# Rescheduling side work around the attention-to-batch-norm boundary: pad clearing, weight means, power-of-two scales and warm-up matmuls

A Trainium2 kernel in raw Bass, reviewed for correctness before it was run.

## The reference

~~~python
import numpy as np
import jax
import jax.numpy as jnp
def _softmax(x, axis=-1):
    return jax.nn.softmax(x, axis=axis)
def _gelu(x):
    return jax.nn.gelu(x, approximate=True)
def _silu(x):
    return jax.nn.silu(x)
def _sigmoid(x):
    return jax.nn.sigmoid(x)
def _layernorm(x, axis=-1, eps=1e-05):
    m = jnp.mean(x, axis=axis, keepdims=True)
    v = jnp.var(x, axis=axis, keepdims=True)
    return (x - m) / jnp.sqrt(v + eps)
def _scatter_add(tgt, idx, src, axis=0):
    return tgt.at[idx].add(src)
def _segment_sum(src, seg, n):
    return jax.ops.segment_sum(src, seg, n)
kernel_name = 'mk_conv_seq_d4_conv_nchw256_r4_f172ab'
def setup_inputs(seed: int=0):
    np.random.seed(seed)
    _w = jnp.asarray
    def _rec_inputs():
        import jax
        import jax.numpy as jnp
        _gk = jax.random.key(seed)
        x = 7.22e-05 + 1 * jax.random.normal(jax.random.fold_in(_gk, 1), (8, 64, 16, 16), jnp.float32)
        return x
    x = _rec_inputs()
    def _L0_conv_setup():
        import jax, jax.numpy as jnp
        import numpy as np
        key = jax.random.key(seed)
        ks = jax.random.split(key, 6)
        B, C, W, H = (8, 64, 16, 16)
        Cq, Cv = (C // 8, C // 2)
        x = jax.random.normal(ks[0], (B, C, W, H), dtype=jnp.float32)
        Wq = jax.random.normal(ks[1], (Cq, C), dtype=jnp.float32) / np.sqrt(C)
        Wk = jax.random.normal(ks[2], (Cq, C), dtype=jnp.float32) / np.sqrt(C)
        Wv = jax.random.normal(ks[3], (Cv, C), dtype=jnp.float32) / np.sqrt(C)
        Wo = jax.random.normal(ks[4], (C, Cv), dtype=jnp.float32) / np.sqrt(Cv)
        gamma = jax.random.normal(ks[5], (1,), dtype=jnp.float32) * 0.1
        return {'x': x, 'Wq': Wq, 'bq': jnp.zeros((Cq,), jnp.float32), 'Wk': Wk, 'bk': jnp.zeros((Cq,), jnp.float32), 'Wv': Wv, 'bv': jnp.zeros((Cv,), jnp.float32), 'Wo': Wo, 'bo': jnp.zeros((C,), jnp.float32), 'gamma': gamma}
    _L0_conv_all = _L0_conv_setup()
    _L0_conv_in = {k: v for k, v in _L0_conv_all.items() if k in ('Wq', 'bq', 'Wk', 'bk', 'Wv', 'bv', 'Wo', 'bo', 'gamma')}
    del _L0_conv_all
    def _L1_conv_setup():
        import jax, jax.numpy as jnp
        import numpy as np
        TEMPERATURE = 1.0
        key = jax.random.key(seed)
        ks = jax.random.split(key, 7)
        B, C, H, W = (4, 64, 16, 16)
        Cqk = C // 8
        s = 0.02
        return {'x': jax.random.normal(ks[0], (B, C, H, W), dtype=jnp.float32), 'Wq': jax.random.normal(ks[1], (Cqk, C), dtype=jnp.float32) * s, 'bq': jax.random.normal(ks[2], (Cqk,), dtype=jnp.float32) * s, 'Wk': jax.random.normal(ks[3], (Cqk, C), dtype=jnp.float32) * s, 'bk': jax.random.normal(ks[4], (Cqk,), dtype=jnp.float32) * s, 'Wv': jax.random.normal(ks[5], (C, C), dtype=jnp.float32) * s, 'bv': jax.random.normal(ks[6], (C,), dtype=jnp.float32) * s}
    _L1_conv_all = _L1_conv_setup()
    _L1_conv_in = {k: v for k, v in _L1_conv_all.items() if k in ('Wq', 'bq', 'Wk', 'bk', 'Wv', 'bv')}
    del _L1_conv_all
    def _L2_conv_setup():
        import jax, jax.numpy as jnp
        import numpy as np
        EPS = 1e-05
        def batch_norm(x, gamma, beta):
            mean = jnp.mean(x, axis=(0, 2, 3), keepdims=True)
            var = jnp.mean((x - mean) ** 2, axis=(0, 2, 3), keepdims=True)
            xhat = (x - mean) * jax.lax.rsqrt(var + EPS)
            return xhat * gamma[None, :, None, None] + beta[None, :, None, None]
        def quantize_w1bit(w):
            E = jax.lax.stop_gradient(jnp.mean(jnp.abs(w)))
            wq = E * jnp.sign(w)
            return w + jax.lax.stop_gradient(wq - w)
        def conv3x3(x, w):
            return jax.lax.conv_general_dilated(x, w, window_strides=(1, 1), padding=((1, 1), (1, 1)), dimension_numbers=('NCHW', 'OIHW', 'NCHW'))
        key = jax.random.key(seed)
        ks = jax.random.split(key, 3)
        B, Cin, Cout, H, W = (32, 64, 64, 56, 56)
        return {'x': jax.random.normal(ks[0], (B, Cin, H, W), jnp.float32), 'gamma0': jnp.ones((Cin,), jnp.float32), 'beta0': jnp.zeros((Cin,), jnp.float32), 'w0': jax.random.normal(ks[1], (Cout, Cin, 3, 3), jnp.float32) * 0.05, 'gamma1': jnp.ones((Cout,), jnp.float32), 'beta1': jnp.zeros((Cout,), jnp.float32), 'w1': jax.random.normal(ks[2], (Cout, Cout, 3, 3), jnp.float32) * 0.05}
    _L2_conv_all = _L2_conv_setup()
    _L2_conv_in = {k: v for k, v in _L2_conv_all.items() if k in ('gamma0', 'beta0', 'w0', 'gamma1', 'beta1', 'w1')}
    del _L2_conv_all
    def _L3_conv_setup():
        import jax, jax.numpy as jnp
        import numpy as np
        EPS = 1e-05
        key = jax.random.key(seed)
        k1, k2, k3 = jax.random.split(key, 3)
        B, C, H, W = (32, 64, 56, 56)
        Cq = C // 4
        x = jax.random.normal(k1, (B, C, H, W), jnp.float32)
        weight = jnp.eye(4, dtype=jnp.float32)[:, :, None] + 0.1 * jax.random.normal(k2, (4, 4, Cq), jnp.float32)
        bias = 0.1 * jax.random.normal(k3, (4, Cq), jnp.float32)
        return {'x': x, 'weight': weight, 'bias': bias}
    _L3_conv_all = _L3_conv_setup()
    _L3_conv_in = {k: v for k, v in _L3_conv_all.items() if k in ('weight', 'bias')}
    del _L3_conv_all
    return {'x': x, 'L0_conv_Wq': _L0_conv_in['Wq'], 'L0_conv_bq': _L0_conv_in['bq'], 'L0_conv_Wk': _L0_conv_in['Wk'], 'L0_conv_bk': _L0_conv_in['bk'], 'L0_conv_Wv': _L0_conv_in['Wv'], 'L0_conv_bv': _L0_conv_in['bv'], 'L0_conv_Wo': _L0_conv_in['Wo'], 'L0_conv_bo': _L0_conv_in['bo'], 'L0_conv_gamma': _L0_conv_in['gamma'], 'L1_conv_Wq': _L1_conv_in['Wq'], 'L1_conv_bq': _L1_conv_in['bq'], 'L1_conv_Wk': _L1_conv_in['Wk'], 'L1_conv_bk': _L1_conv_in['bk'], 'L1_conv_Wv': _L1_conv_in['Wv'], 'L1_conv_bv': _L1_conv_in['bv'], 'L2_conv_gamma0': _L2_conv_in['gamma0'], 'L2_conv_beta0': _L2_conv_in['beta0'], 'L2_conv_w0': _L2_conv_in['w0'], 'L2_conv_gamma1': _L2_conv_in['gamma1'], 'L2_conv_beta1': _L2_conv_in['beta1'], 'L2_conv_w1': _L2_conv_in['w1'], 'L3_conv_weight': _L3_conv_in['weight'], 'L3_conv_bias': _L3_conv_in['bias']}
def reference(x, L0_conv_Wq, L0_conv_bq, L0_conv_Wk, L0_conv_bk, L0_conv_Wv, L0_conv_bv, L0_conv_Wo, L0_conv_bo, L0_conv_gamma, L1_conv_Wq, L1_conv_bq, L1_conv_Wk, L1_conv_bk, L1_conv_Wv, L1_conv_bv, L2_conv_gamma0, L2_conv_beta0, L2_conv_w0, L2_conv_gamma1, L2_conv_beta1, L2_conv_w1, L3_conv_weight, L3_conv_bias):
    import jax
    import jax.numpy as jnp
    def _L0_conv_ref(x, Wq, bq, Wk, bk, Wv, bv, Wo, bo, gamma):
        import jax, jax.numpy as jnp
        import numpy as np
        B, C, W, H = x.shape
        N = W * H
        xf = x.reshape(B, C, N)
        q = jnp.einsum('oc,bcn->bno', Wq, xf) + bq
        k = jnp.einsum('oc,bcn->bon', Wk, xf) + bk[:, None]
        v = jnp.einsum('oc,bcn->bon', Wv, xf) + bv[:, None]
        energy = jnp.einsum('bno,bom->bnm', q, k)
        attn = jax.nn.softmax(energy, axis=-1)
        out = jnp.einsum('bcj,bij->bci', v, attn)
        out = jnp.einsum('oc,bcn->bon', Wo, out) + bo[:, None]
        out = out.reshape(B, C, W, H)
        return gamma * out + x
    def _L1_conv_ref(x, Wq, bq, Wk, bk, Wv, bv):
        import jax, jax.numpy as jnp
        import numpy as np
        TEMPERATURE = 1.0
        B, C, H, W = x.shape
        N = H * W
        xf = x.reshape(B, C, N)
        q = jnp.einsum('oc,bcn->bno', Wq, xf) + bq
        k = jnp.einsum('oc,bcn->bon', Wk, xf) + bk[:, None]
        attn = jax.nn.softmax(jnp.einsum('bno,bom->bnm', q, k), axis=-1)
        v = jnp.einsum('oc,bcn->bon', Wv, xf) + bv[:, None]
        out = jnp.einsum('bcn,bmn->bcm', v, attn).reshape(B, C, H, W)
        return x + out * TEMPERATURE
    def _L2_conv_ref(x, gamma0, beta0, w0, gamma1, beta1, w1):
        import jax, jax.numpy as jnp
        import numpy as np
        EPS = 1e-05
        def batch_norm(x, gamma, beta):
            mean = jnp.mean(x, axis=(0, 2, 3), keepdims=True)
            var = jnp.mean((x - mean) ** 2, axis=(0, 2, 3), keepdims=True)
            xhat = (x - mean) * jax.lax.rsqrt(var + EPS)
            return xhat * gamma[None, :, None, None] + beta[None, :, None, None]
        def quantize_w1bit(w):
            E = jax.lax.stop_gradient(jnp.mean(jnp.abs(w)))
            wq = E * jnp.sign(w)
            return w + jax.lax.stop_gradient(wq - w)
        def conv3x3(x, w):
            return jax.lax.conv_general_dilated(x, w, window_strides=(1, 1), padding=((1, 1), (1, 1)), dimension_numbers=('NCHW', 'OIHW', 'NCHW'))
        out = jax.nn.relu(batch_norm(x, gamma0, beta0))
        shortcut = x
        out = conv3x3(out, quantize_w1bit(w0))
        out = jax.nn.relu(batch_norm(out, gamma1, beta1))
        out = conv3x3(out, quantize_w1bit(w1))
        return out + shortcut
    def _L3_conv_ref(x, weight, bias):
        import jax, jax.numpy as jnp
        import numpy as np
        EPS = 1e-05
        B, C, H, W = x.shape
        Cq = C // 4
        N = B * H * W
        xq = jnp.transpose(x.reshape(B, 4, Cq, H, W), (1, 0, 2, 3, 4))
        mean = xq.mean(axis=(1, 3, 4))
        xc = xq - mean[:, None, :, None, None]
        perm = jnp.transpose(xc, (2, 0, 1, 3, 4)).reshape(Cq, 4, N)
        cov = jnp.einsum('cqn,cpn->cqp', perm, perm) / N
        A = cov + EPS * jnp.eye(4, dtype=x.dtype)
        L = jnp.linalg.cholesky(A)
        U = jnp.swapaxes(L, -1, -2)
        z = jax.scipy.linalg.solve_triangular(U, perm, lower=False)
        z = jnp.transpose(z.reshape(Cq, 4, B, H, W), (1, 2, 0, 3, 4))
        out = jnp.einsum('pqc,qbchw->pbchw', weight, z) + bias[:, None, :, None, None]
        return jnp.transpose(out, (1, 0, 2, 3, 4)).reshape(B, C, H, W)
    def _gn(v, G=32, eps=1e-05):
        B_, C_, H_, W_ = v.shape
        g = v.reshape(B_, G, C_ // G, H_, W_)
        m = jnp.mean(g, axis=(2, 3, 4), keepdims=True)
        s = jnp.var(g, axis=(2, 3, 4), keepdims=True)
        return ((g - m) / jnp.sqrt(s + eps)).reshape(v.shape)
    def _ln_c(v, eps=1e-06):
        m = jnp.mean(v, axis=1, keepdims=True)
        s = jnp.var(v, axis=1, keepdims=True)
        return (v - m) / jnp.sqrt(s + eps)
    def _ln_t(v, eps=1e-05):
        m = jnp.mean(v, axis=-1, keepdims=True)
        s = jnp.var(v, axis=-1, keepdims=True)
        return (v - m) / jnp.sqrt(s + eps)
    def _to_tokens(v):
        B_, C_, H_, W_ = v.shape
        return v.reshape(B_, C_, H_ * W_).transpose(0, 2, 1)
    def _from_tokens(t, like):
        B_, C_, H_, W_ = like.shape
        return t.transpose(0, 2, 1).reshape(B_, C_, H_, W_)
    x = _L0_conv_ref(x, L0_conv_Wq, L0_conv_bq, L0_conv_Wk, L0_conv_bk, L0_conv_Wv, L0_conv_bv, L0_conv_Wo, L0_conv_bo, L0_conv_gamma)
    x = _L1_conv_ref(x, L1_conv_Wq, L1_conv_bq, L1_conv_Wk, L1_conv_bk, L1_conv_Wv, L1_conv_bv)
    x = _L2_conv_ref(x, L2_conv_gamma0, L2_conv_beta0, L2_conv_w0, L2_conv_gamma1, L2_conv_beta1, L2_conv_w1)
    x = _L3_conv_ref(x, L3_conv_weight, L3_conv_bias)
    return x
_drawn_inputs = setup_inputs
def setup_inputs(seed=0):
    import zlib
    import numpy as np
    out = dict(_drawn_inputs(seed))
    spreads = {'L0_conv_bq': (0.0, 0.8),
     'L0_conv_bk': (0.0, 0.8),
     'L0_conv_bv': (0.0, 0.8),
     'L0_conv_bo': (0.0, 0.8),
     'L2_conv_gamma0': (1.0, 0.2),
     'L2_conv_beta0': (0.0, 0.1),
     'L2_conv_gamma1': (1.0, 0.2),
     'L2_conv_beta1': (0.0, 0.1)}
    factors = {'L1_conv_Wq': 8.0,
     'L1_conv_bq': 8.0,
     'L1_conv_Wk': 8.0,
     'L1_conv_bk': 8.0,
     'L1_conv_Wv': 4.996,
     'L1_conv_bv': 8.0}
    for name, (base, spread) in spreads.items():
        noise = np.random.default_rng([zlib.crc32(name.encode()), seed]).standard_normal(out[name].shape)
        drawn = base * np.exp(spread * noise) if base else spread * noise
        out[name] = jnp.asarray(drawn.astype(out[name].dtype))
    for name, factor in factors.items():
        out[name] = (out[name] * factor).astype(out[name].dtype)
    return out
~~~

## The kernel before

This version passed the check below.

Parts that the change does not touch are left out, as marked.

~~~python
from contextlib import ExitStack
import concourse.bass as bass
import numpy as np
from concourse import mybir
F32 = mybir.dt.float32
F16 = mybir.dt.float16
BF16 = mybir.dt.bfloat16
U32 = mybir.dt.uint32
ALU = mybir.AluOpType
ACT = mybir.ActivationFunctionType
AX = mybir.AxisListType
P = 128
B, C, H, W = 8, 64, 16, 16
G = 2
PAIRS = B // G
N = H * W
CH = N // P
FREE = PAIRS * N
LAYERS = 2
ITERS = LAYERS * PAIRS
CQ = C // 8
CV = C // 2
PARTS = ((0, 0), (0, 1), (1, 0), (1, 1), (0, 2), (2, 0), (1, 2), (2, 1))
SPLIT = 3
BLOCK = 32
PART_ROWS = (0, 64, 96)
MAX_ROW, LN_ROW = 0, 32
TAPS = 9
WP = W + 2
HALF = 512
Q = 4
CJ = C // Q
NTOT = B * N
BN_EPS = 1e-5
M2 = 2
WARM = (4, 13, 2, 9, 3, 15)
WARM_START = 6
E_SQUARE_MIN = 1e-37
FP16_ROOM = 128.0
(P_BQK0, P_BQK1, P_GAMMA, P_BO, P_BV0, P_BV1, P_BNG0, P_BNB0, P_BNG1, P_BNB1,
 P_BIAS3, P_BK_FIRST) = range(12)
P_W3 = 12
P_COLS = P_W3 + Q * Q
K_ID = 0
K_MH = K_ID + P
K_FIRST = K_MH + 1
K_AVG = K_FIRST
K_DIF = K_AVG + P
K_REP = K_DIF + P
K_ONES = K_REP + P
K_MASKJ = K_ONES + P
K_HOT = K_MASKJ + C
K_EXPO = K_HOT + Q
K_EPSN = K_EXPO + Q
K_OWN = K_EPSN + Q * Q
K_COLS = K_OWN + G * P
A_P0, A_V0, A_O0, A_P1, A_V1 = (P * n for n in range(5))
A_COLS = 5 * P
# ... lines 59 to 88 left out
def build(nc, x, attn_w, params, consts, select, conv_w, out):
    with ExitStack() as ctx:
        def sb(name, shape, dt=F32):
            return ctx.enter_context(nc.sbuf_tensor(name, shape, dt))
        def sem(name):
            return ctx.enter_context(nc.semaphore(name))
# ... lines 95 to 147 left out
        hot01 = [sb(f"hot01{n}", [P, Q]) for n in range(2)]
        tt = sb("tt", [P, Q, 2 * Q])
        upd = sb("upd", [P, Q, 2 * Q])
        inv = sb("inv", [P, Q - 1])
# ... lines 152 to 155 left out
        res = sb("res", [P, PAIRS, N])
        banks = [ctx.enter_context(nc.psum_tensor(f"bank{n}", [P, HALF], F32)) for n in range(8)]
        pb_rep, pb_v, pb_pv = banks[0], banks[1], banks[3]
        pb_rows = pb_v[:, N:2 * N]
        pb_s, pb_t = [banks[n] for n in (2, 4, 5)], banks[6:8]
        pb_conv = [[banks[n] for n in ns] for ns in ((0, 1, 4, 5), (6, 7, 2, 0))]
        pb_small = banks[3]
        pb_e = banks[5]
        pb_yt = banks[4:6]
        pb_gram = banks[1]
        pb_out = pb_conv[1]
        pb_warm = banks[6]
        pb_mean = banks[4]
        R_COL = 64
        pb_taps = banks[2][:, N:N + C]
        pb_pivot = banks[1][:, N:N + 1]
        pb_bias = banks[4]
        pb_means = banks[2]
        x_in = [sem(f"x_in{n}") for n in range(PAIRS)]
        p0_in, vo0_in, aw1_in = sem("p0_in"), sem("vo0_in"), sem("aw1_in")
        prm_in, id_in, half_in, kst_in = sem("prm_in"), sem("id_in"), sem("half_in"), sem("kst_in")
        cw_in = [sem(f"cw_in{n}") for n in range(2)]
        pads_set = sem("pads_set")
        wv0_mm, wv0_set, const0_set = sem("wv0_mm"), sem("wv0_set"), sem("const0_set")
        gbo_set = sem("gbo_set")
# ... lines 181 to 185 left out
        s_mm, max_out = sem("s_mm"), sem("max_out")
        total_out, ln_out, shift_out = sem("total_out"), sem("ln_out"), sem("shift_out")
        max1_out, max2_out, ln1_out = sem("max1_out"), sem("max2_out"), sem("ln1_out")
        rows_mm, rows_out = sem("rows_mm"), sem("rows_out")
        shift_set, ones16_set = sem("shift_set"), sem("ones16_set")
        pow2_out = sem("pow2_out")
        t_mm, exp_out = sem("t_mm"), sem("exp_out")
        pv_mm, x_out = sem("pv_mm"), sem("x_out")
        dve_step, w3_set = sem("dve_step"), sem("w3_set")
        sign_out, taps_out = sem("sign_out"), sem("taps_out")
        wabs_out, e_mm = sem("wabs_out"), sem("e_mm")
# ... lines 197 to 220 left out
        block = ctx.enter_context(nc.Block())
        def x_of(i):
            lay, b = divmod(i, PAIRS)
            return xs[lay][:, b * N:(b + 1) * N]
        def wait_x(eng, i):
            if i < PAIRS:
                eng.wait_ge(x_in[i], 16)
            else:
                eng.wait_ge(x_out, i - PAIRS + 1)
        def mixed(i):
            return pb_pv[:, 0:N] if i < ITERS - 1 else pb_rep[:, 0:N]
# ... lines 232 to 251 left out
        def _(sp):
            sp.dma_start(xs[0][:, quarter(0)], x[:, quarter(0)]).then_inc(x_in[0], 16)
            sp.dma_start(prm[:], params).then_inc(prm_in, 16)
            sp.dma_start(half[:], select).then_inc(half_in, 16)
            for b in range(2, PAIRS):
# ... lines 257 to 259 left out
            for n in range(2):
                sp.dma_start(cw[n][:], conv_w[n].rearrange("p (t c) -> p t c", t=TAPS)).then_inc(cw_in[n], 16)
            sp.dma_start(kst[:, K_FIRST:], consts[:, K_FIRST:]).then_inc(kst_in, 16)
            for k in range(2):
                sp.wait_ge(res_act, k + 1)
                sp.wait_ge(res_dve, k + 1)
                sp.dma_start(out[:, 2 * k * N:2 * (k + 1) * N].rearrange("p (a n) -> p a n", a=2),
                             res[:, 2 * k:2 * (k + 1)]).then_inc(stored, 16)
            sp.wait_ge(stored, 16 * 2)
        @block.gpsimd
        def _(pool):
            zeroed = [t[:].rearrange("p b r w -> p (b r w)").bitcast(U32) for t in conv_in[0] + conv_in[1]]
            nc.gpsimd.memset(shift[:], 0.0).then_inc(shift_set, 1)
            nc.gpsimd.memset(ones16[:], 1.0).then_inc(ones16_set, 1)
            pool.wait_ge(ones16_set, 1)
            for g in range(G):
                nc.gpsimd.memset(ones16[g * C + LN_ROW:(g + 1) * C], -1.0).then_inc(ones16_set, 1)
                pool.wait_ge(ones16_set, 2 + g)
            nc.gpsimd.memset(zeroed[0], 0).then_inc(pads_set, 1)
            def later_parts(i):
                pool.wait_ge(part0_out, i + 1)
                if i >= 2:
                    pool.wait_ge(part2_out, i - 1)
                some = cut[PART_ROWS[1]:P, i]
                nc.gpsimd.tensor_tensor(some, some, tops(some), ALU.subtract).then_inc(part1_out, 1)
                pool.wait_ge(part1_out, i)
                some = cut[PART_ROWS[2]:P, i]
                nc.gpsimd.tensor_tensor(some, some, tops(some), ALU.subtract).then_inc(part2_out, 1)
            def max_parts(i):
                pool.wait_ge(max_out, 2 * i + 2)
                if i >= 2:
                    pool.wait_ge(rows_mm, i - 1)
                nc.gpsimd.tensor_tensor(shifts_of(i, MAX_ROW + 1), shifts_of(i, MAX_ROW), shift_tops(i, MAX_ROW),
                                        ALU.subtract).then_inc(max1_out, 1)
                pool.wait_ge(max1_out, i + 1)
                nc.gpsimd.tensor_tensor(shifts_of(i, MAX_ROW + 2), shifts_of(i, MAX_ROW + 1),
                                        shift_tops(i, MAX_ROW + 1), ALU.subtract).then_inc(max2_out, 1)
            def ln_parts(i):
                pool.wait_ge(ln_out, i + 1)
                if i >= 2:
                    pool.wait_ge(rows_mm, i - 1)
                nc.gpsimd.tensor_tensor(shifts_of(i, LN_ROW + 1), shifts_of(i, LN_ROW), shift_tops(i, LN_ROW),
                                        ALU.subtract).then_inc(ln1_out, 1)
                pool.wait_ge(ln1_out, i + 1)
                nc.gpsimd.tensor_tensor(shifts_of(i, LN_ROW + 2), shifts_of(i, LN_ROW + 1),
                                        shift_tops(i, LN_ROW + 1), ALU.subtract).then_inc(shift_out, 1)
            pool.wait_ge(pads_set, 1)
            later_parts(1)
            pool.wait_ge(part2_out, 1)
            max_parts(0)
            ln_parts(0)
            pool.wait_ge(shift_out, 1)
            later_parts(2)
            pool.wait_ge(part2_out, 2)
            max_parts(1)
            ln_parts(1)
            pool.wait_ge(shift_out, 2)
            later_parts(3)
            pool.wait_ge(part2_out, 3)
            max_parts(2)
            for i in range(1, ITERS - 1):
                if i == ITERS - 2:
                    pool.wait_ge(prm_in, 16)
                    pool.wait_ge(x_out, PAIRS)
                    nc.gpsimd.tensor_scalar(base[:], x_of(ITERS - 1), prm[:, P_BV1:P_BV1 + 1], 1.0,
                                            ALU.add, ALU.mult).then_inc(base_out, 1)
                    pool.wait_ge(base_out, 1)
                ln_parts(i + 1)
                pool.wait_ge(shift_out, i + 2)
                if PAIRS <= i + 3 < ITERS:
                    later_parts(i + 3)
                    pool.wait_ge(part2_out, i + 3)
                if i + 2 < ITERS:
                    max_parts(i + 2)
                if i < len(zeroed):
                    pool.wait_ge(max2_out, i + 3)
                    nc.gpsimd.memset(zeroed[i], 0).then_inc(pads_set, 1)
                    pool.wait_ge(pads_set, i + 1)
            pool.wait_ge(id_in, 16)
            mh = kst[:, K_MH:K_MH + 1]
            for n in range(2):
                pool.wait_ge(sign_out, n + 1)
                pool.wait_ge(pow2_out, n + 1)
                nc.gpsimd.tensor_scalar(taps[n][:], sign[n][:], bn_t[n][:, 2:3], 1.0,
                                        ALU.mult, ALU.mult).then_inc(taps_out, 1)
            for n in range(2):
                pool.wait_ge(var_out, n + 1)
                if n == 1:
                    pool.wait_ge(lo1_out, PAIRS - 1)
                nc.gpsimd.tensor_tensor(rstd[n][:], mv[n][:, 1:2], mh, ALU.pow).then_inc(rstd_out, 1)
                pool.wait_ge(rstd_out, n + 1)
                pool.wait_ge(z0_out, n + 1)
                nc.gpsimd.tensor_tensor(bn_s[n][:], bn_t[n][:, 4:5], rstd[n][:], ALU.mult).then_inc(scale_out, 1)
                pool.wait_ge(scale_out, n + 1)
                nc.gpsimd.tensor_tensor(bn_b[n][:], mv[n][:, 0:1], bn_s[n][:], ALU.mult).then_inc(shift_part, 1)
                pool.wait_ge(shift_part, n + 1)
                nc.gpsimd.tensor_tensor(bn_b[n][:], bn_t[n][:, 5:6], bn_b[n][:], ALU.subtract).then_inc(shift0_set, 1)
                pool.wait_ge(shift0_set, n + 1)
                for q in range(1, PAIRS):
# ... lines 359 to 361 left out
                    else:
                        pool.wait_ge(hi1_out, n * (PAIRS - 2) + q - 1)
                    nc.gpsimd.tensor_tensor(padded(conv_in[n][1], lanes(0), q), img(act32[lanes(1), quarter(q)]),
                                            padded(conv_in[n][1], lanes(1), q), ALU.subtract).then_inc(lo1_out, 1)
            pool.wait_ge(lo1_out, 2 * (PAIRS - 1))
            expo = [kst[:, K_EXPO + q:K_EXPO + q + 1] for q in range(Q)]
            pivot = tt[:].rearrange("p i r -> p (i r)")[:, ::2 * Q + 1]
            pool.wait_ge(pivot_out, 1)
            nc.gpsimd.tensor_tensor(root[:], pivot[:, 0:2], kst[:, K_EXPO:K_EXPO + 2], ALU.pow).then_inc(root_out, 1)
            pool.wait_ge(root_out, 1)
            pool.wait_ge(pivot_out, 2)
            nc.gpsimd.tensor_tensor(root2[:], pivot[:, 2:3], expo[2], ALU.pow).then_inc(root2_out, 1)
            pool.wait_ge(root2_out, 1)
            pool.wait_ge(pivot_out, 3)
            nc.gpsimd.tensor_tensor(piv[:], pivot[:, 3:4], expo[3], ALU.pow).then_inc(piv_out, 1)
        @block.scalar
        def _(act):
# ... lines 379 to 381 left out
            nc.scalar.preload_act_table_set("natural_log_exp_and_others")
            act.wait_ge(prm_in, 16)
            def value_weights():
                nc.scalar.activation(gbo[:], prm[:, P_BO:P_BO + 1], ACT.Identity,
                                     scale=prm[:, P_GAMMA:P_GAMMA + 1]).then_inc(gbo_set, 1)
                act.wait_ge(wv0_mm, 1)
                nc.scalar.activation(wv0[:], pb_e[:, 0:P], ACT.Identity,
                                     scale=prm[:, P_GAMMA:P_GAMMA + 1]).then_inc(wv0_set, 1)
                act.wait_ge(gbo_set, 1)
                nc.scalar.activation(const0[:], pb_e[:, P:P + 1], ACT.Identity, scale=prm[:, P_GAMMA:P_GAMMA + 1],
                                     bias=gbo[:]).then_inc(const0_set, 1)
            def totals(i, g):
                act.wait_ge(max_out, 2 * i + g + 1)
                for t in range(CH):
                    n = g * CH + t
                    part = pb_s[(2 * i + g) % 3][:, t * N:(t + 1) * N]
                    nc.scalar.activation(part, part, ACT.Exp,
                                         bias=shift[:, i % 2, t, g * C + MAX_ROW:g * C + MAX_ROW + 1],
                                         accum_out=total[:, i % 2, n:n + 1]).then_inc(total_out, 1)
                if g == 1:
                    act.wait_ge(total_out, 4 * i + 4)
                    if i >= 2:
                        act.wait_ge(rows_mm, i - 1)
# ... lines 405 to 419 left out
            nc.scalar.activation(first[:, 1], pb_rep[0:G * BLOCK, 0:N], ACT.Identity,
                                 bias=prm[0:G * BLOCK, P_BK_FIRST:P_BK_FIRST + 1]).then_inc(first_k_out, 1)
            value_weights()
            totals(0, 0)
# ... lines 424 to 442 left out
            for n in range(2):
# ... lines 444 to 448 left out
                act.wait_ge(z0_out, n + 1)
                act.wait_ge(pads_set, 4)
                beta = bn_t[n][:, 5:6]
                rows = lanes(0)
# ... lines 453 to 498 left out
            for k in range(0, PAIRS, 2):
                act.wait_ge(fin_mm, k + 1)
                nc.scalar.activation(res[:, k], pb_out[k][:, 0:N], ACT.Identity,
                                     bias=prm[:, P_BIAS3:P_BIAS3 + 1]).then_inc(res_act, 1)
        @block.tensor
        def _(pe):
            mm = nc.tensor.matmul
            ident = kst[:, K_ID:K_ID + P]
            def value_weights():
                pe.wait_ge(vo0_in, 16)
                pe.wait_ge(prm_in, 16)
                mm(pb_e[:, 0:P], aw[0:C, A_V0:A_V0 + P], aw[0:C, A_O0:A_O0 + P], start=True, stop=True)
                mm(pb_e[:, P:P + 1], aw[0:C, A_O0:A_O0 + P], prm[0:C, P_BV0:P_BV0 + 1],
                   start=True, stop=True).then_inc(wv0_mm, 1)
            one = nc.const_aps.tensor(1.0, (P, 1), BF16)
            filler, filled = one.to_broadcast([P, P]), one.to_broadcast([P, HALF])
            def keep_warm(count, bank=pb_warm):
                for _ in range(count):
                    mm(bank[:], filler, filled, start=True, stop=True)
            def project(i):
# ... lines 519 to 523 left out
                w = A_P0 if i < PAIRS else A_P1
                mm(proj(i), aw[:, w:w + P], x_of(i), start=True, stop=True).then_inc(proj_mm, 1)
            def project_first():
                wait_x(pe, 0)
                pe.wait_ge(p0_in, 16)
                for n, (bank, done) in enumerate(((proj(0), proj_mm), (pb_rep[:, 0:N], first_k_mm))):
                    cols = n * G * CQ
                    mm(bank[0:G * BLOCK], aw[:, A_P0 + cols:A_P0 + cols + G * BLOCK], x_of(0), start=True, stop=True).then_inc(done, 1)
            def replicate(i):
                pe.wait_ge(part2_out, i)
# ... lines 534 to 560 left out
            def scores(i):
# ... lines 562 to 566 left out
                for g in range(G):
                    unit = 2 * i + g
                    if unit >= 3:
                        pe.wait_ge(total_out, CH * (unit - 2))
                    if unit == 2:
                        pe.wait_ge(const0_set, 1)
# ... lines 573 to 590 left out
            def add_shifts(i):
# ... lines 592 to 594 left out
                for g in range(G):
                    rows = slice(C * g, C * (g + 1))
                    mm(pb_t[g][:].rearrange("p (t n) -> p t n", t=CH), ones16[rows, :],
                       shift_t[rows, i % 2, :].unsqueeze(1).to_broadcast([C, CH, N]),
                       start=False, stop=True, skip_group_check=True).then_inc(t_mm, 1)
            def shifts_to_rows(i):
                pe.wait_ge(max2_out, i + 1)
                pe.wait_ge(shift_out, i + 1)
                pe.wait_ge(v_out, i + 1)
                tops = shift[:, i % 2].bitcast(BF16)
                for u in range(CH):
                    last = mm(pb_rows[:, u * P:(u + 1) * P], tops[:, u, 1::2], half[:, 0, :], start=True, stop=True)
                last.then_inc(rows_mm, 1)
            def mix(i):
                pe.wait_ge(v_out, i + 1)
                if i < ITERS - 1:
                    pe.wait_ge(part0_out, min(max(i + 4, PAIRS), ITERS))
                    if i >= 1:
                        pe.wait_ge(x_out, i)
                for g in range(G):
                    pe.wait_ge(exp_out, 2 * i + g + 1)
                    for t in range(CH):
                        last = mm(mixed(i)[g * C:(g + 1) * C], vt[:, i % 2, t, g * C:(g + 1) * C],
                                  probs[:, i % 2, g, t, :], start=(t == 0 and i < ITERS - 1), stop=(t == CH - 1),
                                  skip_group_check=(i == ITERS - 1))
                last.then_inc(pv_mm, 1)
            def last_shortcut():
                pe.wait_ge(base_out, 1)
                pe.wait_ge(id_in, 16)
                mm(mixed(ITERS - 1), ident, base[:], start=True, stop=False, skip_group_check=True)
            def weight_means():
                pe.wait_ge(kst_in, 16)
                pe.wait_ge(wabs_out, 2)
                pe.wait_ge(total_out, 2 * CH * (ITERS - 1))
                for n in range(2):
                    last = mm(pb_mean[:, n:n + 1], kst[:, K_ONES:K_ONES + P], wabs[n][:],
                              start=True, stop=True)
                last.then_inc(e_mm, 1)
            keep_warm(WARM_START, pb_t[0])
            project_first()
            project(1)
            scores(0)
            value_weights()
            project(2)
            replicate(1)
            values(0)
            scores(1)
            scores_t(0)
            shifts_to_rows(0)
            project(3)
            add_shifts(0)
            replicate(2)
            values(1)
            for i in range(ITERS):
                if PAIRS <= i + 3 < ITERS:
                    project(i + 3)
                if i + 2 < ITERS:
                    scores(i + 2)
                if i == ITERS - 2:
                    last_shortcut()
                    weight_means()
                if i + 1 < ITERS:
                    shifts_to_rows(i + 1)
                if i == ITERS - 2:
                    scores_t(ITERS - 1)
                    add_shifts(ITERS - 1)
                mix(i)
                if i + 2 < ITERS:
                    values(i + 2)
                if i + 3 < ITERS:
                    replicate(i + 3)
                if i + 1 < ITERS - 1:
                    scores_t(i + 1)
# ... lines 668 to 693 left out
            def transposed(q):
# ... lines 695 to 697 left out
                for k in range(2):
                    col = (2 * q + k) * P
                    last = nc.tensor.transpose(pb_yt[q % 2][:, k * P:(k + 1) * P], yc[:, col:col + P], ident)
                last.then_inc(yt_mm, 1)
            def gram(q):
                pe.wait_ge(yt_out, q + 1)
                for k in range(2 * q, 2 * q + 2):
                    for g in range(G):
                        last = mm(pb_gram[lanes(g), 0:C], yt[:, k, g, 0:C], yt[:, k, g, :],
                                  start=(k == 0), stop=(k == FREE // P - 1), skip_group_check=True)
                if q == PAIRS - 1:
                    last.then_inc(gram_mm, 1)
            pe.wait_ge(x_out, ITERS - 1)
            pe.wait_ge(stats0_out, PAIRS - 1)
            combine(0, range(PAIRS - 1))
            pe.wait_ge(last_stats, 1)
            combine(0, range(PAIRS - 1, PAIRS))
            keep_warm(WARM[1])
            pe.wait_ge(taps_out, 1)
            pe.wait_ge(x_last, 1)
            for q in range(PAIRS):
                conv(0, q)
            pe.wait_ge(eps1_set, 1)
            pe.wait_ge(stats_out, PAIRS - 1)
            combine(1, range(PAIRS - 1))
            pe.wait_ge(stats_out, PAIRS)
            combine(1, range(PAIRS - 1, PAIRS))
            pe.wait_ge(taps_out, 2)
            for k in range(TAPS):
                last = mm(pb_taps, half[:, 0, :], taps[1][:, k, :], start=(k == 0), stop=(k == TAPS - 1))
            last.then_inc(tap_mm, 1)
            keep_warm(WARM[3])
            pe.wait_ge(z0_out, 2)
            mm(pb_small[:, R_COL:R_COL + Q * Q], kst[:, K_REP:K_REP + P], kst[:, K_EPSN:K_EPSN + Q * Q],
# ... lines 732 to 750 left out
            gram(3)
            keep_warm(WARM[4])
            pe.wait_ge(sum_out, 1)
            mm(pb_means[:, 0:Q], kst[:, K_REP:K_REP + P], sum_q[:], start=True, stop=True).then_inc(means_mm, 1)
            mm(pb_bias[:, 0:1], kst[:, K_AVG:K_AVG + P], sum_all[:], start=True, stop=True).then_inc(sum_mm, 1)
            pe.wait_ge(cov_out, 1)
            mm(pb_small[:, R_COL:R_COL + Q * Q], kst[:, K_REP:K_REP + P],
               cov_q[:].rearrange("p i r -> p (i r)"), start=False, stop=True,
               skip_group_check=True).then_inc(cov_mm, 1)
            keep_warm(WARM[5])
            pe.wait_ge(fw_out, 1)
            weights = final_w[:].rearrange("p q j -> p (q j)")
# ... lines 763 to 770 left out
        def _(dve):
            ve = nc.vector
            steps = [0]
            def step(ins):
                ins.then_inc(dve_step, 1)
                steps[0] += 1
                dve.wait_ge(dve_step, steps[0])
            dve.wait_ge(prm_in, 16)
            def power_of_two(n):
                t, col = bn_t[n], (P_BNG0, P_BNG1)[n]
                step(ve.tensor_reduce(t[:, 0:1], prm[:, col:col + 2], AX.X, ALU.max, apply_absolute_value=True))
                step(ve.tensor_scalar(t[:, 1:2], t[:, 0:1], 1e-30, 1.0 / FP16_ROOM, ALU.max, ALU.mult))
                step(ve.tensor_scalar(t[:, 2:3].bitcast(U32), t[:, 1:2].bitcast(U32), 0x7F800000, None,
                                      ALU.bitwise_and))
                ve.reciprocal(t[:, 3:4], t[:, 2:3]).then_inc(pow2_out, 1)
                dve.wait_ge(pow2_out, n + 1)
                step(ve.tensor_scalar(t[:, 4:6], prm[:, col:col + 2], t[:, 3:4], None, ALU.mult))
            def weight_sum(n):
                dve.wait_ge(cw_in[n], 16)
                ve.tensor_reduce(wabs[n][:], cw[n][:], AX.XY, ALU.add,
                                 apply_absolute_value=True).then_inc(wabs_out, 1)
            def maxima(i, g):
                if i == 0:
                    dve.wait_ge(shift_set, 1)
                if i >= 2:
                    dve.wait_ge(rows_mm, i - 1)
                dve.wait_ge(s_mm, 2 * i + g + 1)
                ve.tensor_reduce(shift[:, i % 2, :, g * C + MAX_ROW],
                                 pb_s[(2 * i + g) % 3][:].rearrange("p (t n) -> p t n", t=CH),
                                 AX.X, ALU.max, negate=True).then_inc(max_out, 1)
            def first_parts(i):
                dve.wait_ge(proj_mm, i + 1)
                if i == 0:
                    ve.tensor_scalar(first[:, 0], proj(0)[0:G * BLOCK],
                                     prm[0:G * BLOCK, P_BQK0:P_BQK0 + 1], None,
                                     ALU.add).then_inc(part0_out, 1)
                    return
                bias = bias_of(i)
                ve.tensor_scalar(cut[:, i], proj(i), prm[:, bias:bias + 1], None, ALU.add).then_inc(part0_out, 1)
            def queries_keys(i):
                dve.wait_ge(rep_mm, i)
                ve.tensor_copy(qk[:, i].rearrange("p o n -> p (o n)"), pb_rep[:]).then_inc(qk_out, 1)
            def values_out(i):
# ... lines 814 to 816 left out
                ve.tensor_copy(vt[:, i % 2],
                               pb_v[:, 0:CH * P].rearrange("p (t c) -> p t c", t=CH)).then_inc(v_out, 1)
            def add_shortcut(i):
                lay, b = divmod(i, PAIRS)
                dve.wait_ge(pv_mm, i + 1)
                if i == 0:
                    dve.wait_ge(const0_set, 1)
                const = const0[:] if lay == 0 else prm[:, P_BV1:P_BV1 + 1]
                cols = slice(b * N, (b + 1) * N)
                ve.scalar_tensor_tensor(xs[lay + 1][:, cols], mixed(i), const, xs[lay][:, cols],
                                        ALU.add, ALU.add).then_inc(x_out, 1)
            def statistics(b):
                dve.wait_ge(x_out, ITERS - PAIRS + b + 1)
                some = stats[0][:, 6 * b:6 * b + 6]
                ve.bn_stats(some, xs[LAYERS][:, b * N:(b + 1) * N]).then_inc(stats0_out if b else stats0_raw, 1)
                if b == 0:
                    dve.wait_ge(stats0_raw, 1)
                    ve.tensor_scalar(some[:, M2:M2 + 1], some[:, M2:M2 + 1], BN_EPS * PAIRS * N, None,
                                     ALU.add).then_inc(stats0_out, 1)
            def mean_squares():
                dve.wait_ge(e_mm, 1)
                step(ve.tensor_copy(emean[:], pb_mean[:, 0:2]))
                step(ve.tensor_tensor(esq[:], emean[:, 0:1], emean[:, 0:1], ALU.mult))
            first_parts(0)
            first_parts(1)
            maxima(0, 0)
            maxima(0, 1)
            queries_keys(1)
            first_parts(2)
            maxima(1, 0)
            values_out(0)
            maxima(1, 1)
            first_parts(3)
            queries_keys(2)
            for i in range(ITERS):
                if i >= 1:
                    add_shortcut(i - 1)
                if i + 1 < ITERS:
                    values_out(i + 1)
                if i >= 1 and i + 2 < ITERS:
                    queries_keys(i + 2)
                if PAIRS <= i + 3 < ITERS:
                    first_parts(i + 3)
                if i + 2 < ITERS:
                    maxima(i + 2, 0)
                    maxima(i + 2, 1)
                if i == PAIRS + 1:
                    for n in range(2):
                        weight_sum(n)
                    power_of_two(0)
                if i >= PAIRS + 1:
                    statistics(i - PAIRS - 1)
                if i == ITERS - 2:
                    power_of_two(1)
                    ve.tensor_copy(tt[:, :, Q:2 * Q],
                                   prm[:, P_W3:P_W3 + Q * Q].rearrange("p (i r) -> p i r", i=Q)).then_inc(w3_set, 1)
                    mean_squares()
            dve.wait_ge(pv_mm, ITERS)
            ve.bn_stats(stats[0][:, 6 * 3:], mixed(ITERS - 1)).then_inc(last_stats, 1)
            dve.wait_ge(last_stats, 1)
            dve.wait_ge(kst_in, 16)
            def first_inputs(n):
                if n == 1:
                    dve.wait_ge(lo1_first, 1)
                step(ve.tensor_scalar(act32[:, quarter(0)], z0[n][:], rstd[n][:], bn_t[n][:, 5:6],
                                      ALU.mult, ALU.add))
                ve.tensor_scalar(padded(conv_in[n][1], lanes(1), 0), img(act32[lanes(1), quarter(0)]), 0.0, None,
                                 ALU.max).then_inc(hi1_first, 1)
                for g, done, lo_out in ((1, (hi1_first, n + 1), lo1_first), (0, (hi0_out, n * PAIRS + 1), lo0_out)):
# ... lines 886 to 905 left out
            for n in range(2):
                dve.wait_ge(comb_mm, n + 1)
                ve.bn_aggr(mv[n][:], pb_small[:, 0:2 * 6 * PAIRS]).then_inc(var_out, 1)
                dve.wait_ge(var_out, n + 1)
                t = bn_t[n]
                src = xs[LAYERS][:, quarter(0)] if n == 0 else pb_conv[0][0][:, 0:N]
                ve.tensor_scalar(z0[n][:], src, mv[n][:, 0:1], bn_t[n][:, 4:5], ALU.subtract,
                                 ALU.mult).then_inc(z0_out, 1)
                dve.wait_ge(rstd_out, n + 1)
                dve.wait_ge(z0_out, n + 1)
                dve.wait_ge(pads_set, 4)
                first_inputs(n)
                high_parts(n, 1)
                low_part(n, 1)
                if n == 0:
                    step(ve.tensor_scalar(esq[:], esq[:], E_SQUARE_MIN, None, ALU.max))
                    high_parts(0, 2)
                    low_part(0, 2)
                    conv0_statistics(0)
                    step(ve.reciprocal(einv[:], esq[:]))
                    high_parts(0, 3)
                    low_part(0, 3)
                    step(ve.tensor_scalar(eps1[:], einv[:], BN_EPS * PAIRS * N, None, ALU.mult))
                    dve.wait_ge(stats_out, 1)
                    ve.tensor_tensor(stats[1][:, M2:M2 + 1], stats[1][:, M2:M2 + 1], eps1[:],
                                     ALU.add).then_inc(eps1_set, 1)
                    conv0_statistics(1)
                    ve.tensor_scalar(nscale[:], emean[:, 1:2], -1.0 / (G * N), None, ALU.mult).then_inc(pivot_set, 1)
                    ve.tensor_scalar(nxm[:], mv[0][:, 0:1], -1.0, None, ALU.mult).then_inc(pivot_set, 1)
                    conv0_statistics(2)
                    conv0_statistics(3)
                else:
                    high_parts(1, 2)
                    low_part(1, 2)
                    high_parts(1, 3)
                    low_part(1, 3)
            for q in range(PAIRS):
                dve.wait_ge(conv_mm, PAIRS + q + 1)
                dve.wait_ge(xc_out, q + 1)
                ve.scalar_tensor_tensor(yc[:, quarter(q)], pb_conv[1][q][:, 0:N], emean[:, 1:2],
                                        xc[:, quarter(q)], ALU.mult, ALU.add,
                                        accum_out=sums[:, q:q + 1]).then_inc(yc_out, 1)
            dve.wait_ge(yc_out, PAIRS)
            step(ve.tensor_reduce(sum_all[:], sums[:], AX.X, ALU.add))
            ve.tensor_scalar(sum_q[:], hot, sum_all[:], None, ALU.mult).then_inc(sum_out, 1)
            dve.wait_ge(gram_mm, 1)
            step(ve.tensor_tensor(gmask[:].rearrange("p q j -> p (q j)"), pb_gram[:, 0:C],
                                  kst[:, K_MASKJ:K_MASKJ + C], ALU.mult))
            step(ve.tensor_reduce(cov[:, 0:Q], gmask[:], AX.X, ALU.add))
            ve.tensor_tensor(cov_q[:], cov[:].unsqueeze(1).to_broadcast([P, Q, Q]),
                             hot.unsqueeze(2).to_broadcast([P, Q, Q]),
                             ALU.mult).then_inc(cov_out, 1)
            dve.wait_ge(means_mm, 1)
            step(ve.tensor_copy(means[:], pb_means[:, 0:Q]))
            step(ve.tensor_tensor(dd[:], means[:].unsqueeze(2).to_broadcast([P, Q, Q]),
                                  means[:].unsqueeze(1).to_broadcast([P, Q, Q]), ALU.mult))
            dve.wait_ge(cov_mm, 1)
            dve.wait_ge(w3_set, 1)
            rep = pb_small[:, R_COL:R_COL + Q * Q].rearrange("p (i r) -> p i r", i=Q)
            step(ve.tensor_tensor(tt[:, :, 0:Q], rep, dd[:], ALU.subtract))
            def products(j):
                left, cols = Q - 1 - j, 2 * Q - 1 - j
                row = tt[:, j:j + 1, j + 1:].to_broadcast([P, left, cols])
                lij = tt[:, j, j + 1:Q].unsqueeze(2).to_broadcast([P, left, cols])
                return tt[:, j + 1:, j + 1:], upd[:, j + 1:, j + 1:], row, lij
            below, some, row, lij = products(0)
            step(ve.tensor_tensor(some, row, lij, ALU.mult))
            ve.scalar_tensor_tensor(below, below, tt[:, 0, 0:1], some,
                                    ALU.mult, ALU.subtract).then_inc(pivot_out, 1)
            for j in range(1, Q - 1):
                below, some, row, lij = products(j)
# ... lines 977 to 987 left out
            ve.scalar_tensor_tensor(final_w[:], kst[:, K_MASKJ:K_MASKJ + C].rearrange("p (q j) -> p q j", q=Q),
                                    piv[:], coef[:].unsqueeze(2).to_broadcast([P, Q, CJ]),
                                    ALU.mult, ALU.mult).then_inc(fw_out, 1)
            for k in range(1, PAIRS, 2):
                dve.wait_ge(fin_mm, k + 1)
                ve.tensor_scalar(res[:, k], pb_out[k][:, 0:N], prm[:, P_BIAS3:P_BIAS3 + 1], None,
                                 ALU.add).then_inc(res_dve, 1)
def kernel(**inputs):
    import concourse.bacc as bacc
# ... lines 997 to 1041 left out
    t = {name: nc.dram_tensor(name, v.shape, mybir.dt.from_np(v.dtype), kind="ExternalInput").ap()
         for name, v in arrays.items()}
    out = nc.dram_tensor("out", (P, FREE), F32, kind="ExternalOutput").ap()
# ... lines 1045 to 1051 left out
~~~

## The change

The change moves work that the attention loop does not need out of its last trips. The pads of all four convolution inputs are cleared at the start on GpSimd, the first batch norm's power-of-two scale is prepared while the Vector engine still waits for projections, and the mean absolute weights are multiplied out after the batch statistics are combined. Their PSUM columns move to bank 7, which is free by then, and the Vector engine reads them between parts of the first convolution's input. Three filler matmuls on bank 4 take the old place of the weight means, and one warm-up count shrinks to match.

~~~diff
--- before.py
+++ after.py
@@ -32,10 +32,11 @@
 CJ = C // Q
 NTOT = B * N
 BN_EPS = 1e-5
 M2 = 2
-WARM = (4, 13, 2, 9, 3, 15)
+WARM = (4, 11, 2, 9, 3, 15)
 WARM_START = 6
+LAST_WAIT = 3
 E_SQUARE_MIN = 1e-37
 FP16_ROOM = 128.0
 (P_BQK0, P_BQK1, P_GAMMA, P_BO, P_BV0, P_BV1, P_BNG0, P_BNB0, P_BNG1, P_BNB1,
  P_BIAS3, P_BK_FIRST) = range(12)
@@ -164,9 +165,9 @@
         pb_yt = banks[4:6]
         pb_gram = banks[1]
         pb_out = pb_conv[1]
         pb_warm = banks[6]
-        pb_mean = banks[4]
+        pb_mean = banks[7]
         R_COL = 64
         pb_taps = banks[2][:, N:N + C]
         pb_pivot = banks[1][:, N:N + 1]
         pb_bias = banks[4]
@@ -274,9 +275,10 @@
             pool.wait_ge(ones16_set, 1)
             for g in range(G):
                 nc.gpsimd.memset(ones16[g * C + LN_ROW:(g + 1) * C], -1.0).then_inc(ones16_set, 1)
                 pool.wait_ge(ones16_set, 2 + g)
-            nc.gpsimd.memset(zeroed[0], 0).then_inc(pads_set, 1)
+            for n in range(len(zeroed)):
+                nc.gpsimd.memset(zeroed[n], 0).then_inc(pads_set, 1)
             def later_parts(i):
                 pool.wait_ge(part0_out, i + 1)
                 if i >= 2:
                     pool.wait_ge(part2_out, i - 1)
@@ -302,9 +304,9 @@
                                         ALU.subtract).then_inc(ln1_out, 1)
                 pool.wait_ge(ln1_out, i + 1)
                 nc.gpsimd.tensor_tensor(shifts_of(i, LN_ROW + 2), shifts_of(i, LN_ROW + 1),
                                         shift_tops(i, LN_ROW + 1), ALU.subtract).then_inc(shift_out, 1)
-            pool.wait_ge(pads_set, 1)
+            pool.wait_ge(pads_set, 4)
             later_parts(1)
             pool.wait_ge(part2_out, 1)
             max_parts(0)
             ln_parts(0)
@@ -317,25 +319,22 @@
             later_parts(3)
             pool.wait_ge(part2_out, 3)
             max_parts(2)
             for i in range(1, ITERS - 1):
-                if i == ITERS - 2:
-                    pool.wait_ge(prm_in, 16)
-                    pool.wait_ge(x_out, PAIRS)
-                    nc.gpsimd.tensor_scalar(base[:], x_of(ITERS - 1), prm[:, P_BV1:P_BV1 + 1], 1.0,
-                                            ALU.add, ALU.mult).then_inc(base_out, 1)
-                    pool.wait_ge(base_out, 1)
                 ln_parts(i + 1)
                 pool.wait_ge(shift_out, i + 2)
                 if PAIRS <= i + 3 < ITERS:
                     later_parts(i + 3)
                     pool.wait_ge(part2_out, i + 3)
                 if i + 2 < ITERS:
                     max_parts(i + 2)
-                if i < len(zeroed):
-                    pool.wait_ge(max2_out, i + 3)
-                    nc.gpsimd.memset(zeroed[i], 0).then_inc(pads_set, 1)
-                    pool.wait_ge(pads_set, i + 1)
+                if i == ITERS - 3:
+                    pool.wait_ge(max2_out, ITERS)
+                    pool.wait_ge(prm_in, 16)
+                    pool.wait_ge(x_out, PAIRS)
+                    nc.gpsimd.tensor_scalar(base[:], x_of(ITERS - 1), prm[:, P_BV1:P_BV1 + 1], 1.0,
+                                            ALU.add, ALU.mult).then_inc(base_out, 1)
+                    pool.wait_ge(base_out, 1)
             pool.wait_ge(id_in, 16)
             mh = kst[:, K_MH:K_MH + 1]
             for n in range(2):
                 pool.wait_ge(sign_out, n + 1)
@@ -622,11 +621,9 @@
                 pe.wait_ge(base_out, 1)
                 pe.wait_ge(id_in, 16)
                 mm(mixed(ITERS - 1), ident, base[:], start=True, stop=False, skip_group_check=True)
             def weight_means():
-                pe.wait_ge(kst_in, 16)
                 pe.wait_ge(wabs_out, 2)
-                pe.wait_ge(total_out, 2 * CH * (ITERS - 1))
                 for n in range(2):
                     last = mm(pb_mean[:, n:n + 1], kst[:, K_ONES:K_ONES + P], wabs[n][:],
                               start=True, stop=True)
                 last.then_inc(e_mm, 1)
@@ -651,9 +648,10 @@
                 if i + 2 < ITERS:
                     scores(i + 2)
                 if i == ITERS - 2:
                     last_shortcut()
-                    weight_means()
+                    pe.wait_ge(total_out, 2 * CH * (ITERS - 1))
+                    keep_warm(LAST_WAIT, banks[4])
                 if i + 1 < ITERS:
                     shifts_to_rows(i + 1)
                 if i == ITERS - 2:
                     scores_t(ITERS - 1)
@@ -707,12 +705,14 @@
                                   start=(k == 0), stop=(k == FREE // P - 1), skip_group_check=True)
                 if q == PAIRS - 1:
                     last.then_inc(gram_mm, 1)
             pe.wait_ge(x_out, ITERS - 1)
+            pe.wait_ge(kst_in, 16)
             pe.wait_ge(stats0_out, PAIRS - 1)
             combine(0, range(PAIRS - 1))
             pe.wait_ge(last_stats, 1)
             combine(0, range(PAIRS - 1, PAIRS))
+            weight_means()
             keep_warm(WARM[1])
             pe.wait_ge(taps_out, 1)
             pe.wait_ge(x_last, 1)
             for q in range(PAIRS):
@@ -781,8 +781,10 @@
                 step(ve.tensor_reduce(t[:, 0:1], prm[:, col:col + 2], AX.X, ALU.max, apply_absolute_value=True))
                 step(ve.tensor_scalar(t[:, 1:2], t[:, 0:1], 1e-30, 1.0 / FP16_ROOM, ALU.max, ALU.mult))
                 step(ve.tensor_scalar(t[:, 2:3].bitcast(U32), t[:, 1:2].bitcast(U32), 0x7F800000, None,
                                       ALU.bitwise_and))
+            def by_power(n):
+                t, col = bn_t[n], (P_BNG0, P_BNG1)[n]
                 ve.reciprocal(t[:, 3:4], t[:, 2:3]).then_inc(pow2_out, 1)
                 dve.wait_ge(pow2_out, n + 1)
                 step(ve.tensor_scalar(t[:, 4:6], prm[:, col:col + 2], t[:, 3:4], None, ALU.mult))
             def weight_sum(n):
@@ -836,10 +838,12 @@
             def mean_squares():
                 dve.wait_ge(e_mm, 1)
                 step(ve.tensor_copy(emean[:], pb_mean[:, 0:2]))
                 step(ve.tensor_tensor(esq[:], emean[:, 0:1], emean[:, 0:1], ALU.mult))
+            power_of_two(0)
             first_parts(0)
             first_parts(1)
+            by_power(0)
             maxima(0, 0)
             maxima(0, 1)
             queries_keys(1)
             first_parts(2)
@@ -859,19 +863,16 @@
                     first_parts(i + 3)
                 if i + 2 < ITERS:
                     maxima(i + 2, 0)
                     maxima(i + 2, 1)
-                if i == PAIRS + 1:
+                if i == ITERS - 2:
                     for n in range(2):
                         weight_sum(n)
-                    power_of_two(0)
                 if i >= PAIRS + 1:
                     statistics(i - PAIRS - 1)
                 if i == ITERS - 2:
                     power_of_two(1)
-                    ve.tensor_copy(tt[:, :, Q:2 * Q],
-                                   prm[:, P_W3:P_W3 + Q * Q].rearrange("p (i r) -> p i r", i=Q)).then_inc(w3_set, 1)
-                    mean_squares()
+                    by_power(1)
             dve.wait_ge(pv_mm, ITERS)
             ve.bn_stats(stats[0][:, 6 * 3:], mixed(ITERS - 1)).then_inc(last_stats, 1)
             dve.wait_ge(last_stats, 1)
             dve.wait_ge(kst_in, 16)
@@ -917,8 +918,9 @@
                 first_inputs(n)
                 high_parts(n, 1)
                 low_part(n, 1)
                 if n == 0:
+                    mean_squares()
                     step(ve.tensor_scalar(esq[:], esq[:], E_SQUARE_MIN, None, ALU.max))
                     high_parts(0, 2)
                     low_part(0, 2)
                     conv0_statistics(0)
@@ -933,8 +935,10 @@
                     ve.tensor_scalar(nscale[:], emean[:, 1:2], -1.0 / (G * N), None, ALU.mult).then_inc(pivot_set, 1)
                     ve.tensor_scalar(nxm[:], mv[0][:, 0:1], -1.0, None, ALU.mult).then_inc(pivot_set, 1)
                     conv0_statistics(2)
                     conv0_statistics(3)
+                    ve.tensor_copy(tt[:, :, Q:2 * Q],
+                                   prm[:, P_W3:P_W3 + Q * Q].rearrange("p (i r) -> p i r", i=Q)).then_inc(w3_set, 1)
                 else:
                     high_parts(1, 2)
                     low_part(1, 2)
                     high_parts(1, 3)
~~~

## The check

The check is the build for the chip, then a run in the instruction-level simulator with its race detector on. The run must end, and the outputs must be finite and agree with the reference within bounds. The ways it can end:

A. it passes
B. a data race: two accesses to the same memory (SBUF, PSUM or DRAM) that nothing orders, a PSUM bank conflict among them
C. a semaphore race: a wait that different increments can meet, or an increment or clear that is not ordered with a wait and can change what the wait sees
D. deadlock or hang: instructions wait on each other for ever, whether the build finds the cycle, the simulator stops, or the run times out
E. NaN or inf turns up in an output or on the way
F. wrong values: finite, but they differ from the reference by more than the check allows
G. a read of memory that was never written or still holds another tile's data, or an access out of bounds
H. the build refuses the kernel: no space, an operand or instruction that the hardware rules do not allow, or a check of the builder such as low-precision accumulation
I. the chip stops the program with an error

## The review, before the run

**Bank 7 as `pb_mean` (highest risk).**
- Bank 7 is also `pb_t[1]` and `pb_conv[1][1]`.
- The earlier user is the transposed scores of trip 7, read by ScalarE's exponentials. `mix(7)` waits `exp_out` up to 16, so those reads are done before TensorE reaches `weight_means()`. `last_stats` lies later still.
- Between the write and `ve.tensor_copy(emean[:], pb_mean[:, 0:2])`, TensorE runs `keep_warm(WARM[1])` on bank 6 and `conv(0, q)` on banks 0, 1, 4 and 5. None of these is bank 7.
- The next writer is `conv(1, 1)`. TensorE first waits `eps1_set` and `z0_out` 2. DVE issues both after the stepped copy in `mean_squares()`, so the read is ordered before the overwrite.
- The two columns each use `start=True, stop=True`. Clearing has_written bits does not erase the first column's data.

**Bank 4 filler.**
- `pb_s` rotates over banks 2, 4, 5. Unit 13 is on bank 4, unit 14 on bank 5 and unit 15 on bank 2.
- `pe.wait_ge(total_out, 2 * CH * (ITERS - 1))` is 28, which is two increments for each of units 0 to 13. ScalarE's in-place exponentials on bank 4 are therefore finished.
- DVE's maxima of unit 13 came before them through `max_out`.
- The next user is `conv(0, 2)`, on the same engine.

**Deadlock around the moved weight means.**
- `weight_sum` now runs in DVE trip 6. It needs only `cw_in` and work already issued.
- TensorE waits `wabs_out` 2 after `last_stats`, which DVE signals after its whole loop. DVE waits `e_mm` after `comb_mm`.
- Between `combine(0, …)` and `e_mm`, TensorE waits only on `wabs_out`, which is already met. There is no cycle.

**`kst_in`.** The wait now stands before `combine(0, …)`, the first visible use of the late constants. `last_shortcut` uses the identity under `id_in`. `scores_t` and `add_shifts` already run in early trips without `kst_in`.

**Pads.**
- Four memsets give four increments, and every visible wait is for 4: GpSimd, DVE and ScalarE.
- The targets are disjoint, and no consumer writes `conv_in` before its wait.
- The dropped `max2_out` waits ordered nothing else. The old code already ran `max_parts(2)` and `max_parts(6)` into `ln_parts` without them. Those instructions touch other rows of `shift`, and reuse of a slot is held by `rows_mm`.

**`base`.**
- It is emitted at the end of trip 5 instead of the start of trip 6, which is the same place in the GpSimd stream.
- `x_out` at 4 means `xs[1]` quarter 3 is written.
- `max_parts(7)` needs `scores(7)` from TensorE trip 5 and `rows_mm` 6 from trip 4. Both precede `last_shortcut` in trip 6.
- DVE's copy from `pb_rep` for trip 7 precedes `maxima(7, 1)`. Bank 0 is therefore free when `last_shortcut` writes it.

**Power-of-two split.**
- `power_of_two(0)` follows the `prm_in` wait, and each of its instructions is stepped.
- `by_power(0)` reads column 2 after that step, then waits its own `pow2_out` before scaling columns 4 and 5.
- GpSimd's two waits on `pow2_out` still match increments 1 and 2. GpSimd and ScalarE read columns 4 and 5 only after `z0_out`.

**Vector temporaries.**
- `emean` and `esq` are produced before the clamp, `einv`, `eps1`, `nscale` and `yc`. All are DVE reads later in program order, with steps between dependents.
- The copy into the right half of `tt` comes well before `dve.wait_ge(w3_set, 1)`, and nothing reads `tt` sooner.
- `step` numbers its waits as it emits them, so moved calls renumber consistently.

**Numerics and build.** The arithmetic and operand shapes are unchanged, and only filler counts differ. The new names are defined where used.

The place that deserves the least trust is bank 7 between `weight_means()` and `mean_squares()`, because the convolution and combine bodies are partly left out. The visible bank tables leave no second user there.

Chances: A 89%, B 4%, C 1%, D 2%, E 0.5%, F 2%, G 0.5%, H 0.5%, I 0.5%.

Forecast: A

## The result

The version passed the check. It also gave the right result on a Trainium2 chip.

## An earlier try

An earlier version of this change failed with a data race:

~~~text
RaceCondition: Single-core race (core 0)
READ(kst) without proper synchronization with prior op WRITE(kst) that updates kst_in to 16, but this READ only waited on kst_in >= 0. The prior op is SDMA packets on HWDGE queue of SP (qSPDynamicHW) engines 0,1,2,3,4,5,6,7,8,9,10,11,12,13,14,15 (#9 on engine 0).
Prior Instruction I-61 :  SP DMACopy out=[dt.float32@kst_set+129:[[985, 128], [1, 856]]] in=[dt.float32@consts_set+129:[[985, 128], [1, 856]]] queue=qSPDynamicHW mode=Copy oob_is_err=True cce_op=AluOpType.bypass single_packet=False ant_dge_precooked=True  update:S[kst_in]+=16
Current Instruction I-820 :  PE Matmult wait:S[stats0_out]>=3 out=[dt.float32@bank3_set:[[512, 128], [1, 18]]] in=[dt.float32@stats0_set:[[24, 128], [1, 18]], dt.float32@kst_set+729:[[985, 128], [1, 128]]] start_tensor_calc=True stop_tensor_calc=True tile_size=(128, 128) tile_position=(0, 0) 
~~~

From that version to this one:

~~~diff
--- before.py
+++ after.py
@@ -616,19 +616,18 @@
                         last = mm(mixed(i)[g * C:(g + 1) * C], vt[:, i % 2, t, g * C:(g + 1) * C],
                                   probs[:, i % 2, g, t, :], start=(t == 0 and i < ITERS - 1), stop=(t == CH - 1),
                                   skip_group_check=(i == ITERS - 1))
                 last.then_inc(pv_mm, 1)
             def last_shortcut():
                 pe.wait_ge(base_out, 1)
                 pe.wait_ge(id_in, 16)
                 mm(mixed(ITERS - 1), ident, base[:], start=True, stop=False, skip_group_check=True)
             def weight_means():
-                pe.wait_ge(kst_in, 16)
                 pe.wait_ge(wabs_out, 2)
                 for n in range(2):
                     last = mm(pb_mean[:, n:n + 1], kst[:, K_ONES:K_ONES + P], wabs[n][:],
                               start=True, stop=True)
                 last.then_inc(e_mm, 1)
             keep_warm(WARM_START, pb_t[0])
             project_first()
             project(1)
             scores(0)
@@ -701,18 +700,19 @@
             def gram(q):
                 pe.wait_ge(yt_out, q + 1)
                 for k in range(2 * q, 2 * q + 2):
                     for g in range(G):
                         last = mm(pb_gram[lanes(g), 0:C], yt[:, k, g, 0:C], yt[:, k, g, :],
                                   start=(k == 0), stop=(k == FREE // P - 1), skip_group_check=True)
                 if q == PAIRS - 1:
                     last.then_inc(gram_mm, 1)
             pe.wait_ge(x_out, ITERS - 1)
+            pe.wait_ge(kst_in, 16)
             pe.wait_ge(stats0_out, PAIRS - 1)
             combine(0, range(PAIRS - 1))
             pe.wait_ge(last_stats, 1)
             combine(0, range(PAIRS - 1, PAIRS))
             weight_means()
             keep_warm(WARM[1])
             pe.wait_ge(taps_out, 1)
             pe.wait_ge(x_last, 1)
             for q in range(PAIRS):
~~~

## Which parts matter

Each of these was run through the same check:

- the change without its part at lines 278 to 326 (from `nc.gpsimd.memset(zeroed[0], 0).then_inc(pads_set, 1)`) of the kernel before: failed with a data race ("RaceCondition: Single-core race (core 0) / WRITE(base) without proper synchronization with prior op READ(base) which is PE instruction #160, but this WRITE is only synchronized with PE instructions through #145. / Prior Instruction I-785 :  PE Matmult wait:S[id_in]>=16 out=[dt.float32@bank0_set:[[512, 128], [1, 256]]] in=[dt.float32@base_set:[[256, 128], [1, 256]], dt.float32@kst_set:[[985, 128], [1, 128]]] start_tensor_calc=True stop_tensor_calc=False tile_size=(128, 128) tile_position=(0, 0) ")
- the change without its part at lines 334 to 655 (from `if i < len(zeroed):`) of the kernel before: deadlocked ("DeadlockException: Deadlock detected! / simulate(): machine quiescent with 8 timeline(s) still parked — deadlock: /   core 0 I-1254: parked on SemWait { wait: SyncWait { sync_type: semaphore, id: 143, ant_name: Some("pv_mm"), wait_mode: sem_ge_imm, wait_value: Some(7), wait_reg: None }, receive_overhead_ns: 7 }")
- the change without its part at lines 871 to 937 (from `ve.tensor_copy(tt[:, :, Q:2 * Q],`) of the kernel before: deadlocked ("DeadlockException: Deadlock detected! / simulate(): machine quiescent with 10 timeline(s) still parked — deadlock: /   core 0 I-1244: parked on SemWait { wait: SyncWait { sync_type: semaphore, id: 150, ant_name: Some("e_mm"), wait_mode: sem_ge_imm, wait_value: Some(1), wait_reg: None }, receive_overhead_ns: 7 }")

## Why

**The late constants.** The previous kernel had TensorE wait `kst_in` inside `weight_means()`, called in its loop, so every later TensorE read of `kst` was covered. Moving the call behind `combine(0, …)` moved the wait behind an earlier reader.

The earlier try had this slip. The detector reported "this READ only waited on kst_in >= 0" for a matmul that starts at `kst` column 729. Counting the constants, `K_OWN` is 729. Eighteen columns at `bank3` fit three quarters of six statistics. The passing version puts `pe.wait_ge(kst_in, 16)` in front of `combine(0, range(PAIRS - 1))`.

**The weight means and their reader.** TensorE issues `weight_means()` after `pe.wait_ge(x_out, ITERS - 1)` and `pe.wait_ge(last_stats, 1)`. `add_shortcut(6)` gives the seventh `x_out` in the Vector loop's last trip, and `last_stats` follows that loop. So `mean_squares()` must also come after the loop, and it now stands in the `n == 0` branch.

The run without the third part confirms this. `mean_squares()` stayed in trip `i == ITERS - 2`, ahead of `add_shortcut(6)`. The Vector engine parked on `e_mm` 1. By the printed lines TensorE could not pass the wait for `x_out` 7, so it never reached the matmul that increments `e_mm`.

**`base`, exactly once.** The new block runs at the end of trip `i == ITERS - 3`, the same place in the GpSimd stream as the start of the next trip. The first two parts together make that move.
- Without the first part, the old block stays beside the new one and `base` is written twice. The first write's `base_out` releases `last_shortcut()`, and the second write races with that matmul's read, as reported.
- Without the second part, the old block is gone and the new one absent, so nothing increments `base_out`. TensorE stops in `last_shortcut()`, before `mix(6)`. The reported wait for `pv_mm` 7 matches `add_shortcut(6)`, which needs `mix(6)`.

**Bank 7.** Its previous reader is ScalarE's exponential of the last transposed scores. `mix(7)` waits for `exp_out` 16 before TensorE goes on. By the bank tables the next writer is `conv(1, 1)`. Its call is left out, but it needs the second batch norm's statistics, which TensorE combines behind `pe.wait_ge(eps1_set, 1)`, which the Vector engine raises after the stepped copy into `emean`. Keeping `pb_mean` on bank 4 was not run. `conv(0, 2)` uses that bank, and the left-out convolution body would decide the order.

**Filler on bank 4.** `total_out` at 28 covers units 0 to 13, and unit 13 is the last on bank 4. The wait that stood inside `weight_means()` was kept in the loop, in front of the fillers. Dropping it was not run.

**Pads and scales.** Four memsets give four `pads_set` increments, and every printed wait on it after the change is for 4. `power_of_two(0)` steps each instruction before `by_power(0)` reads column 2, and `pow2_out` keeps its two increments in order.

**Not settled.** The part runs remove groups of edits. They show that the halves of a move belong together, and do not test each wait alone. The memset order, the filler bank and the scale split rest on the full pass and the code. Whether the change saves time is not shown.

## On a chip

A simulator pass alone would leave open whether the same orderings hold under the chip's timing; the result adds that this version gave the right values on a Trainium2 chip. Whether the filler counts (`WARM`, `LAST_WAIT`) keep the array at full rate is not shown; the Trainium skill's page "TensorE: Matmul & The Clock Gate" says the clock depends on recent activity in a free-running window, so that needs a timing on hardware.

## The review in hindsight

The forecast was right. Two of its steps bear directly on the runs shown. The review noted that the `kst_in` wait "now stands before `combine(0, …)`, the first visible use of the late constants"; the earlier try failed at exactly that read. It also placed `weight_sum`, `last_stats`, `comb_mm` and `e_mm` in code order on both engines and found no cycle; the run without the third part deadlocks on `e_mm` once `mean_squares()` is put back in the loop.

Its account of `base` ("the same place in the GpSimd stream") is also correct.

Bank 7 was named the place that deserves the least trust, because the convolution and combine bodies are partly left out; the visible orders on it, through `exp_out` and `eps1_set`, were right. The runs shown failed elsewhere, on a wait that moved with its helper, and on moves carried out by half.

## What to carry to other kernels

When a helper that contains a wait is moved later, list every read and write on that engine between its old and new place: a wait also covers later instructions on its engine, not only the helper's own. When a producer moves behind a wait for another engine's progress, check that its consumer on that engine stands after that progress too, and walk both engines in code order. Check that a moved instruction is neither left behind nor lost: a second copy of a writer can race with readers that the first copy's semaphore released, and a missing one can park for ever an engine that waits for its increment.
